# A change to a kernel

A Trainium2 kernel in raw Bass. Each change is traced through the code before it is run; then its result is given, and at the end why.

## The inputs

The reference program's inputs, by name, type and shape:

~~~text
x: float32 [32, 32, 512]
ctx_1024: float32 [32, 257, 512]
mask_1x1xSxS2_ik0: int32 [1, 1, 32, 257]
L0_xattn_Wq: float32 [512, 512]
L0_xattn_bq: float32 [512]
L0_xattn_Wk: float32 [512, 512]
L0_xattn_bk: float32 [512]
L0_xattn_Wv: float32 [512, 512]
L0_xattn_bv: float32 [512]
L0_xattn_Wo: float32 [512, 512]
L0_xattn_bo: float32 [512]
L0_attn_Wq: float32 [512, 512]
L0_attn_bq: float32 [512]
L0_attn_Wk: float32 [512, 512]
L0_attn_bk: float32 [512]
L0_attn_Wv: float32 [512, 512]
L0_attn_bv: float32 [512]
L0_ffn_W1: float32 [8, 512, 2048]
L0_ffn_W2: float32 [8, 2048, 512]
L0_ffn_Wg: float32 [512, 8]
L0_ffn_bg: float32 [8]
~~~

## The kernel

This version passes the check below. Parts that the changes do not touch are left out, as marked.

~~~python
from contextlib import ExitStack
from itertools import count
import concourse.bass as bass
from concourse import mybir
F32 = mybir.dt.float32
F16 = mybir.dt.float16
I32 = mybir.dt.int32
U32 = mybir.dt.uint32
ALU = mybir.AluOpType
ACT = mybir.ActivationFunctionType
AX_X = mybir.AxisListType.X
P = 128
B, S, D = 32, 32, 512
# ... lines 14 to 16 left out
KC = D // P
HC = P // DK
T = B * S
NT = T // P
PB = 2
STEPS = B // PB
# ... lines 23 to 25 left out
LAST_ROWS = 4 * PB * (D // P)
LM = 256
PAIRS = PB * KC
P_BLOCKS = 2 * KC * LM // P + 1
E, FF = 8, 2048
# ... lines 31 to 39 stand in the diff
PIECES = 8
NF = D // 2
# ... lines 42 to 50 left out
SG = 2.0 ** 6
S2 = 2.0 ** 7
# ... lines 53 to 55 left out
def perceiver_block(nc, i, out):
    ctx = ExitStack()
    with ctx:
        def sem(name):
            return ctx.enter_context(nc.semaphore(name))
        KB = 1024
        arena = ctx.enter_context(nc.sbuf_tensor("arena", [P, 204 * KB // 4], F32))
        banks = [ctx.enter_context(nc.psum_tensor(f"bank{n}", [P, 512], F32)) for n in range(8)]
        BA, BB, BC, BD, BE, BF, BG, BH = banks
        PROJ_BANKS = (BA, BB, BE)
        SCORE_BANKS = (BC, BD, BF, BH)
        HALF = P // 2
# ... lines 68 to 78 left out
        def view(off, shape, dt, parts=P):
# ... lines 80 to 92 left out
            def take(self, shape, dt, parts=P):
                v = view(self.at, shape, dt, parts)
                self.at += -(-size(shape, dt) // 32) * 32
                assert self.at <= self.end, (self.at, self.end)
                return v
        keep = Region(0, 28 * KB)
# ... lines 99 to 123 left out
        ones16 = keep.take([P], F16)
        wg_stage = keep.take([KC, E], F32)
        wg_hl = [keep.take([KC, E], F16) for _ in range(2)]
        bg_bc = keep.take([E], F32)
# ... lines 128 to 134 stand in the diff
        top, top2 = (keep.take([NT], F32) for _ in range(2))
        most = keep.take([1], F32)
        order_key = keep.take([E], F32)
        by_expert_consts = keep.take([4, E], F32)
        key_offset, rank_at, expert_no, cap_of = (by_expert_consts[:, n] for n in range(4))
        counts, expert_rank, sorted_counts, order_f = (keep.take([E], F32) for _ in range(4))
        order = keep.take([E], I32)
        place, pair_table = (keep.take([E, E], F32) for _ in range(2))
        ids_table = keep.take([E, 2, E], F32)
        ids_sum = keep.take([E, 2], F32)
        ids_by_expert = [keep.take([E, 2], F32), keep.take([E, 2], F32, parts=CB), keep.take([E, 2], F32)]
        token_cap = keep.take([NT], F32)
        more_rounds = keep.take([1], I32)
        ids = [keep.take([E, 2], I32), keep.take([E, 2], I32, parts=CB)]
        quarter_ids = keep.take([E, 2], I32)
        quarter_offset = keep.take([2], F32)
# ... lines 151 to 223 left out
        PW = KC * 512
        PIECE = 8 * KB
        e_stage = ([view((172 + 8 * n) * KB, [PW], F32) for n in range(4)]
# ... lines 227 to 233 left out
            return 16 * sum(PARTS[:n]) if isinstance(n, int) else n * 32 - 16 * LEAN
        def fat_before(n):
# ... lines 236 to 247 stand in the diff
        w_hl = [[view(at + n * PIECE // 2, [PW], F16) for n in range(2)] for at in piece_at]
        l2_f = xhat1
# ... lines 250 to 265 left out
        sums_sc recip_done p_hi p_lo q_ready vl_ready pe_waits pv_ps pv_hi pv_free att_copied
        wo_ps x1_done fold_ps fold_hi fold_free wt_sums wt_halves wt_rows ab_split abias_ps abias_done wt_hi wt_lo spec_ps spec_done
# ... lines 268 to 274 stand in the diff
        pv_rows = BG[:].rearrange("p (c b h q) -> p c b h q", b=PB, c=KC, h=2)
        def mixing_of(st):
            k, n = divmod(st - 3, 3)
            return (k, n) if 0 <= k < 3 and n < 2 else None
        def from_zero(count):
            return max(count, 0) if isinstance(count, int) else count
# ... lines 281 to 288 left out
        def _(sp):
# ... lines 290 to 336 left out
            for m in range(STEPS):
# ... lines 338 to 340 left out
                if m == 1:
# ... lines 342 to 344 left out
                    for src, dst in ((i["slot_iota"], slot_iota), (i["tri16"], tri16), (i["ones16"], ones16),
# ... lines 346 to 349 left out
                        sp.dma_start(dst, src).then_inc(s["gate_landed"], 16)
# ... lines 351 to 355 left out
                if m + 3 == STEPS:
                    sp.wait_ge(s["split_lo"], STEPS)
                    for n in range(2):
                        sp.dma_start(dft[n], i["dft16"][n]).then_inc(s["dft_landed"], 16)
# ... lines 360 to 399 stand in the diff
                        expert_pieces(r * E + e, e)
                sp.wait_ge(s["scattered"], 32 * E * ROUNDS - 16 * LEAN)
            sp.wait_ge(s["scattered"], rows_before(E))
        @block.gpsimd
        def _(pool):
# ... lines 405 to 428 left out
                pool.sem_inc(s["pool_waits"], 1)
                g.tensor_tensor(p_last_f[:, js], sm[:, js, LM], recip[:, js], ALU.mult).then_inc(s["last_f32"], 1)
                pool.wait_ge(s["last_f32"], m * 2 + (1 + b))
                pool.sem_inc(s["pool_waits"], 1)
# ... lines 433 to 435 left out
                pool.sem_inc(s["pool_waits"], 1)
# ... lines 437 to 441 left out
                    pool.sem_inc(s["pool_waits"], 1)
# ... lines 443 to 458 left out
                pool.sem_inc(s["pool_waits"], 1)
# ... lines 460 to 468 left out
                pool.sem_inc(s["pool_waits"], 1)
                pool.wait_ge(s["pv_free"], m * 2 + 2)
                pool.sem_inc(s["pool_waits"], 1)
# ... lines 472 to 478 left out
                pool.sem_inc(s["pool_waits"], 1)
# ... lines 480 to 527 left out
            def scatter(n, e):
                for part in range(parts_of(n)):
                    if part == 0 and parts_of(n) == 2:
                        pool.wait_ge(s["y_head"], fat_before(n) + 1)
                    else:
                        pool.wait_ge(s["y_out"], n + 1)
                    pool.sem_inc(s["pool_waits"], 1)
                    g.indirect_dma_start(out=out_rows[part], out_offset=bass.IndirectOffsetOnAxis(
# ... lines 536 to 538 left out
                                         ).then_inc(s["scattered"], 16)
            def gather_tokens(n, e):
                for part in range(parts_of(n)):
                    g.indirect_dma_start(out=x_rows[part], out_offset=None, in_=i["l2_dram"],
                                         in_offset=bass.IndirectOffsetOnAxis(ap=ids[part][:, e, 0:1].bitcast(U32), axis=0)
# ... lines 544 to 552 stand in the diff
                if e > 0:
                    scatter(n - 1, e - 1)
                else:
                    pool.wait_ge(s["x2_stored"], 16)
                for part in range(parts_of(n)):
                    g.indirect_dma_start(out=x2_rows[part], out_offset=None, in_=x2_dram_rows[part],
# ... lines 559 to 568 stand in the diff
                for e in range(E):
                    expert(r * E + e, e)
                scatter(r * E + (E - 1), E - 1)
            pool.wait_ge(s["l2_stored"], 64)
            round_(0, True)
            pool.wait_ge(s["routed"], 1)
            with pool.If(pool.value_load(more_rounds[0:1, 0:1], min_val=0, max_val=1) > 0):
                with pool.Fori(1, ROUNDS) as r:
                    pool.wait_ge(s["scattered"], rows_before(r * E))
                    pool.sem_inc(s["pool_waits"], 1)
                    round_(r)
        @block.scalar
        def _(act):
            a = nc.scalar
            def hi(dst, src, scale):
                return a.activation(dst, src, ACT.Copy, scale=scale)
            def weight_hi(dst, src, landed, scale):
                act.wait_ge(s[landed], 16)
                hi(dst[0], src, scale).then_inc(s["w_hi"], 1)
# ... lines 588 to 678 left out
            def step(st, par, landed, cur=True, nxt=True, mixing=None):
# ... lines 680 to 710 left out
                if st - 2 in OUT_STEPS:
                    n = OUT_STEPS.index(st - 2)
                    act.wait_ge(s[f"wo_landed{n}"], 16)
                    hi(wo[0][:, 2 * n:2 * n + 2], wo_stage, SW).then_inc(s["w_hi"], 1)
                if cur:
                    act.wait_ge(s["att_copied"], from_zero(st * (2 * HC) - 2 * HC))
# ... lines 717 to 730 left out
            for st in range(1, STEPS - 1):
                step(st, st % 2, (st + 1) // 2 * 16 + 16 * (st % 2 == 0), mixing=mixing_of(st))
            step(STEPS - 1, 1, 0, nxt=False)
            step(STEPS, 0, 0, cur=False, nxt=False)
# ... lines 735 to 743 stand in the diff
                if t in LN_GROUPS[5]:
                    act.wait_ge(s["l2_normal"], t - HT + 1)
                else:
                    act.wait_ge(s["ln_out"], 2 * NT + (t + 1 if t < HT else t - 1))
                hi(l2_tile(0, t), l2_f[:, t, :], 1.0).then_inc(s["l2_hi"], 1)
            def gate_transpose_out(t):
                act.wait_ge(s["lt_ps"], t + 1)
                a.activation(l2T[:, t].rearrange("p h c x -> p (h c x)"), (BG, BH)[t % 2][:].bitcast(F16), ACT.Copy
                             ).then_inc(s["lt_done"], 1)
            for n, (m, c, half) in enumerate(SPEC_ORDER):
                if n == 6:
                    tokens_hi(ln1T_tile, NT, 1)
# ... lines 756 to 763 stand in the diff
                if n == 20:
# ... lines 765 to 777 left out
            gate_transpose_out(HT + 1)
# ... lines 779 to 787 stand in the diff
                    act.wait_ge(s["h_lo"], from_zero(n * 8 + k - 3))
                    a.activation(hid_f[k % 4][:, :, slots],
                                 H_BANKS[k % 4][:, 0:2 * CAP].rearrange("p (c x) -> p c x", c=2)[:, :, slots],
# ... lines 791 to 797 stand in the diff
                    elif k == 2:
# ... lines 799 to 811 stand in the diff
                else:
                    with act.Fori(1, E - 1) as e:
                        expert(r * E + e)
                expert(r * E + (E - 1), nxt=False)
            experts(0)
            act.wait_ge(s["routed"], 1)
            with act.If(act.value_load(more_rounds[0:1, 0:1], min_val=0, max_val=1) > 0):
                with act.Fori(1, ROUNDS) as r:
                    act.wait_ge(s["y_ps"], r * (2 * E))
# ... lines 821 to 824 left out
        def _(dve):
            v = nc.vector
            chain = count(1)
            def lo(dst, src, scale, h):
                return v.scalar_tensor_tensor(dst, src, scale, h, ALU.mult, ALU.subtract)
            def variances(ts, scale=1.0):
                for t in ts:
                    last = v.bn_aggr(mean_var[:, t, :], stats[:, t, :])
                last.then_inc(s["chain_dve"], 1)
                dve.wait_ge(s["chain_dve"], next(chain))
                v.tensor_scalar(var_eps[:, ts[0]:ts[-1] + 1], mean_var[:, ts[0]:ts[-1] + 1, 1], EPS, scale, ALU.add,
                                ALU.mult).then_inc(s["ln_var"], 1)
# ... lines 837 to 865 left out
            def query_lo(n):
                half, c = divmod(n, KC)
                cols = slice(half * D, (half + 1) * D)
# ... lines 869 to 1044 left out
            def x1(t):
                dve.wait_ge(s["wo_ps"], t + 1)
                v.scalar_tensor_tensor(x_tok[:, t, :], (BE, BF, BA, BB)[t % 4][:], 1.0 / (SX * SW), x_tok[:, t, :],
                                       ALU.mult, ALU.add).then_inc(s["x1_done"], 1)
# ... lines 1049 to 1053 left out
            last.then_inc(s["chain_dve"], 1)
            dve.wait_ge(s["chain_dve"], next(chain))
# ... lines 1056 to 1062 left out
            last.then_inc(s["chain_dve"], 1)
            dve.wait_ge(s["chain_dve"], next(chain))
            variances(LN_GROUPS[3])
# ... lines 1066 to 1072 stand in the diff
                bs = slice(half * (B // 2), (half + 1) * (B // 2))
                k_, v_ = (spec[m][half][:, 2 * parity:2 * parity + 2] for m in (1, 2))
                by_batch = prod.rearrange("p r (b q) -> p r b q", q=S)
                done = BIND_PRODUCTS[half][parity]
                dve.wait_ge(s["spec_done"], BIND_SPECTRA[half][parity])
                v.tensor_tensor(prod, k_, v_, ALU.mult).then_inc(s["products"], 1)
                dve.wait_ge(s["products"], done + 1)
                v.reduce_sum(bind_sums[:, 0:2, parity, bs], by_batch, AX_X).then_inc(s["products"], 1)
                dve.wait_ge(s["products"], done + 2)
                v.tensor_tensor(prod[:, 0], k_[:, 0], v_[:, 1], ALU.mult)
                v.tensor_tensor(prod[:, 1], k_[:, 1], v_[:, 0], ALU.mult).then_inc(s["products"], 1)
                dve.wait_ge(s["products"], done + 3)
                v.reduce_sum(bind_sums[:, 2:4, parity, bs], by_batch, AX_X).then_inc(s["products"], 1)
                dve.wait_ge(s["products"], done + 4)
# ... lines 1087 to 1090 left out
                if parity == 0:
                    last.then_inc(s["chain_dve"], 1)
                    dve.wait_ge(s["chain_dve"], next(chain))
# ... lines 1094 to 1116 left out
            def x2(t):
# ... lines 1118 to 1121 left out
                v.tensor_tensor(both, both, even.unsqueeze(1).broadcast_to((P, 2, NF)), ALU.add
                                ).then_inc(s["chain_dve"], 1)
                dve.wait_ge(s["chain_dve"], next(chain))
                v.tensor_tensor(both[:, 0], both[:, 0], odd, ALU.add)
                v.tensor_tensor(both[:, 1], both[:, 1], odd, ALU.subtract).then_inc(s["x2_done"], 1)
                dve.wait_ge(s["x2_done"], t + 1)
                return v.bn_stats(stats[:, t, :], x_tok[:, t, :])
# ... lines 1129 to 1142 stand in the diff
            last.then_inc(s["chain_dve"], 1)
            dve.wait_ge(s["chain_dve"], next(chain))
            variances(LN_GROUPS[4], SX ** -2)
            dve.wait_ge(s["wg_split"], 1)
            lo(wg_hl[1], wg_stage, SG, wg_hl[0]).then_inc(s["wg_split"], 1)
# ... lines 1148 to 1151 left out
            for n, (t, u) in ((5, LN_GROUPS[5]), (6, LN_GROUPS[6])):
                x2(t)
                x2(u).then_inc(s["chain_dve"], 1)
                dve.wait_ge(s["chain_dve"], next(chain))
                variances((t, u), SX ** -2)
                if n == 5:
                    dve.wait_ge(s["ln_rstd"], n + 1)
                    v.scalar_tensor_tensor(shift[:, t:u + 1], mean_var[:, t:u + 1, 0], -1.0, rstd[:, t:u + 1],
                                           ALU.mult, ALU.mult).then_inc(s["l2_shift"], 1)
            normalise(6, l2_f)
# ... lines 1162 to 1168 stand in the diff
                return z.unsqueeze(2).broadcast_to((P, NT, E))
            dve.wait_ge(s["logits_ps"], 1)
            v.scalar_tensor_tensor(
                logits, BC[:, 0:NT * E].rearrange("p (t e) -> p t e", e=E), 1.0 / (SX * SG), by_tile(bg_bc),
                ALU.mult, ALU.add).then_inc(s["chain_dve"], 1)
            dve.wait_ge(s["chain_dve"], next(chain))
            v.reduce_max(top, logits, AX_X).then_inc(s["chain_dve"], 1)
            dve.wait_ge(s["chain_dve"], next(chain))
            v.tensor_tensor(is_max, logits, by_expert(top), ALU.is_equal).then_inc(s["chain_dve"], 1)
            dve.wait_ge(s["chain_dve"], next(chain))
            v.tensor_tensor(score, is_max, by_tile(rank_order), ALU.mult).then_inc(s["chain_dve"], 1)
            dve.wait_ge(s["chain_dve"], next(chain))
            v.reduce_max(top2, score, AX_X).then_inc(s["chain_dve"], 1)
# ... lines 1182 to 1195 stand in the diff
                    v.tensor_tensor(perm[:, ts], slot_iota.unsqueeze(1).broadcast_to((P, HT, CAP)),
                                    rank[:, ts].unsqueeze(2).broadcast_to((P, HT, CAP)), ALU.is_equal
                                    ).then_inc(s["perm_done"], 1)
            def first_gathered(c):
                dve.wait_ge(s["first_ps"], c + 1)
                last = v.tensor_copy(xs[:, :, c, :], FIRST_BANKS[c][:, 0:2 * CAP].rearrange("p (z x) -> p z x", z=2))
                if c % 2:
                    last.then_inc(s["xs_done"], 1)
            def gathered(n):
                slots = slice(0, caps_of(n))
                dve.wait_ge(s["xt_ps"], n)
                for z in range(2):
                    v.tensor_copy(xs[:, z, :, slots],
                                  (BG, BH)[z][:].bitcast(F16)[:, 0:KC * CAP].rearrange("p (c x) -> p c x", c=KC)[:, :, slots]
                                  ).then_inc(s["xs_done"], 1)
            def over_pairs(z):
                return z.unsqueeze(1).broadcast_to((P, E, E))
            def along_pairs(z):
                return z.unsqueeze(2).broadcast_to((P, E, E))
            def chained(op):
# ... lines 1216 to 1263 stand in the diff
                    dve.wait_ge(s["y_ps"], n * 2 + 2)
                    v.scalar_tensor_tensor(y_rows[0], BC[:], 1.0 / (S2 * SH), x2_rows[0], ALU.mult, ALU.add
                                           ).then_inc(s["y_out"], 1)
                    return
                dve.wait_ge(s["y_main"], fat_before(n) + 1)
                v.scalar_tensor_tensor(y_rows[0], BC[:], 1.0 / (S2 * SH), x2_rows[0], ALU.mult, ALU.add
                                       ).then_inc(s["y_head"], 1)
                dve.wait_ge(s["y_ps"], n * 2 + 2)
                v.scalar_tensor_tensor(y_rows[1], BD[:, 0:P], 1.0 / (S2 * SH), x2_rows[1], ALU.mult, ALU.add
                                       ).then_inc(s["y_out"], 1)
            def expert(n, prev=True, nxt=True, first=False):
                slots = slice(0, caps_of(n))
                if prev:
                    rows_out(n - 1)
                for k in range(FC // 2):
                    dve.wait_ge(s["h_hi"], n * 8 + k + 1)
                    v.scalar_tensor_tensor(hid_hl[1][:, 2 * k:2 * k + 2, slots], hid_f[k % 4][:, :, slots], SH,
                                           hid_hl[0][:, 2 * k:2 * k + 2, slots], ALU.mult, ALU.subtract
                                           ).then_inc(s["h_lo"], 1)
# ... lines 1283 to 1315 stand in the diff
                    sort_ids(r)
                    for k in range(PIECES - 2):
                        piece_lo(r * E, k)
                    gathered(r * E)
                expert(r * E, prev=False, first=first)
# ... lines 1321 to 1330 left out
            with dve.If(dve.value_load(more_rounds[0:1, 0:1], min_val=0, max_val=1) > 0):
# ... lines 1332 to 1336 left out
                with dve.Fori(1, ROUNDS) as r:
                    v.tensor_scalar(own_rank, own_rank, -float(CAP), None, ALU.add).then_inc(s["ranks_moved"], 1)
                    dve.wait_ge(s["scattered"], rows_before(r * E))
# ... lines 1340 to 1342 left out
        def _(pe):
            m = nc.tensor
            def product(out_ap, pairs):
                pairs = list(pairs)
                for n, (w, x) in enumerate(pairs):
                    last = m.matmul(out_ap, w, x, start=(n == 0), stop=(n == len(pairs) - 1))
                return last
# ... lines 1350 to 1436 left out
            def fold(n):
# ... lines 1438 to 1444 left out
                for parity, part, cols in ((0, 0, slice(0, cos_even)), (0, 1, slice(cos_even, NF)),
                                           (1, 1, slice(0, cos_odd)), (1, 0, slice(cos_odd, NF))):
                    w = [u[:, part, c * P:(c + 1) * P] for u in wt[mm][parity]]
                    pairs = [(u, z[:, parity, cols]) for u, z in hl_passes(w, half_dft)]
# ... lines 1449 to 1467 left out
            def step(st, cur=True):
# ... lines 1469 to 1484 left out
                def attention(b):
                    for c in range(KC):
                        pairs = [(v_hl[u][:, b * 2 + kt, c * P:(c + 1) * P], pT[b][:, (z * KC + c) * 2 + kt, :])
                                 for kt in range(2) for u, z in ((0, 0), (0, 1), (1, 0))]
                        pairs.append((vl_cur[:, b * KC + c, :], pT[b][:, P_BLOCKS - 1, :]))
                        cols = slice((c * PB + b) * HALF, (c * PB + b + 1) * HALF)
# ... lines 1491 to 1613 left out
            def keep_clock(times):
                for _ in range(times):
                    m.matmul(BF[:].rearrange("p (c x) -> p c x", c=KC), ones16,
# ... lines 1617 to 1628 stand in the diff
                    for t in ts:
                        last = m.matmul(FIRST_BANKS[c][:, z * CAP:(z + 1) * CAP], l2_tile(z, t)[:, c * P:(c + 1) * P],
# ... lines 1631 to 1638 left out
            def slot_ids(r):
                pe.wait_ge(s["own_done"], 1)
# ... lines 1641 to 1657 left out
            def last_slots(cs):
                for c in cs:
                    w = [z.rearrange("p (f d) -> p f d", f=KC) for z in w_hl[4 + c]]
                    for g in range(KC):
                        f = c * KC + g
                        for u, z in ((0, 0), (1, 0), (0, 1)):
                            for j in range(KC):
                                last = m.matmul(BD[j * CB:(j + 1) * CB, 0:P], hid_hl[z][:, f, P:CAP],
                                                w[u][:, g, j * P:(j + 1) * P],
                                                start=(f == 0 and u + z == 0), stop=(f == FC - 1 and z == 1))
                last.then_inc(s["y_ps"], 1)
            def expert(n, nxt=True, first=False):
# ... lines 1670 to 1676 stand in the diff
                        w = [z.rearrange("p (c f) -> p c f", c=KC) for z in w_hl[k // 2]]
                        last = product(H_BANKS[k % 4][:, f * CAP:f * CAP + cap],
                                       [(w[u][:, c, at:at + P], xs[:, z, c, 0:cap]) for c in range(KC)
                                        for u, z in ((0, 0), (0, 1), (1, 0))])
                    last.then_inc(s["h_ps"], 1)
                    if first and k == 1:
                        slot_ids(0)
                pe.wait_ge(s["y_out"], n)
                for c in range(KC):
                    pe.wait_ge(s["e_lo"], n * 8 + 5 + c)
                    w = [z.rearrange("p (f d) -> p f d", f=KC) for z in w_hl[4 + c]]
                    for g in range(KC):
                        f = c * KC + g
                        if f % 2 == 0:
                            pe.wait_ge(s["h_lo"], n * 8 + f // 2 + 1)
                        for u, z in ((0, 0), (1, 0), (0, 1)):
                            last = m.matmul(BC[:], hid_hl[z][:, f, 0:P], w[u][:, g, :],
                                            start=(f == 0 and u + z == 0), stop=(f == FC - 1 and z == 1))
                    if c == KC - 1 and parts == 2:
                        last.then_inc(s["y_main"], 1)
                    if c % 2 and parts == 2:
                        last_slots((c - 1, c))
                    elif c % 2:
                        last.then_inc(s["y_ps"], 1)
                    if nxt and c == (1 if first else 0):
                        token_transposes(n + 1)
# ... lines 1703 to 1721 left out
              + [(m, 2 * a + r, 1) for ms in ((1, 2), (0,)) for a in range(2) for m in ms for r in range(2)])
BIND_SPECTRA = ((4, 10), (16, 20))
# ... lines 1724 to 1730 stand in the diff
LN_GROUPS = [range(HT), range(HT, NT)] * 2 + [range(HT), range(HT, HT + 2), range(HT + 2, NT)]
def host_constants():
# ... lines 1733 to 1743 left out
    hi = fs.astype(np.float16)
# ... lines 1745 to 1754 left out
    half_hi = half.astype(np.float16)
    mid_row = np.zeros((P, h + 2), np.float16)
    mid_row[0, :h + 1] = SW * (np.arange(h + 1) % 2)
    return {
# ... lines 1759 to 1766 left out
        "tri16": np.triu(np.ones((P, P), np.float16), 1),
        "ones16": np.ones((P, P), np.float16),
# ... lines 1769 to 1775 stand in the diff
    }
def lay_out(x, ctx_1024, mask_1x1xSxS2_ik0, L0_xattn_Wq, L0_xattn_bq, L0_xattn_Wk, L0_xattn_bk, L0_xattn_Wv,
# ... lines 1778 to 1821 left out
~~~

## The check

Each version is built for the chip and then run in the instruction-level simulator with its race detector on. The run must end, and the outputs must be finite and agree with the reference within bounds. A version can fail by a data race, a semaphore race, a deadlock, NaN or inf, wrong values, a read of memory that it has not written, or a refusal by the build. The simulator fills memory that was never written with NaN and refuses most reads of bytes that still belong to an earlier tile. The race detector takes semaphore waits and drains, with what follows from them, as order. Queue order serves between TensorE's matmuls and transposes, except in the row-tile case below; on another engine it does not order a compute instruction's write after an earlier compute instruction's read, whatever the distance. It also counts as data races, when nothing orders them, two engines on one PSUM bank and 32-partition quadrant, reads included; two matmuls from different row tiles of one tiling mode into one bank and quadrant; and two Pool instructions in which different Q7 cores both read or both write the same 16 partitions, the cores being counted from each operand's start partition. A wait on an engine's compute instruction covers its earlier compute instructions. Most reads of SBUF or PSUM bytes last written under another tensor's name are refused, padding included.

## Change 1, to the kernel above

~~~diff
--- before.py
+++ after.py
@@ -31,9 +31,9 @@
 FC = FF // P
 CAP = 160
 CB = CAP - P
-CAPS = (160, 160, 160, 160, 136, 112, 136, 120)
-STATIC = 2
-RANK_AT = (0, 1, 2, 3, 4, 7, 5, 6)
+CAPS = (160, 160, 144, 136, 120, 136, 112, 88)
+HALVED = 2
+RANK_AT = (0, 1, 2, 3, 5, 4, 6, 7)
 PARTS = [2 if cap > P else 1 for cap in CAPS]
 LEAN = PARTS.count(1)
 ROUNDS = 1 - (min(CAPS) - T) // CAP
@@ -128,7 +128,7 @@
         rank_order = keep.take([E], F32)
         tok_ids = keep.take([NT, 2], F16)
         own_ids = keep.take([NT, E, 2], F16)
-        own_rank = keep.take([NT], F32)
+        own_rank, first_rank = (keep.take([NT], F32) for _ in range(2))
         id_offset = keep.take([2], F32)
         logits, is_max, score, slot_of = (keep.take([NT, E], F32) for _ in range(4))
         onehot16 = keep.take([NT, E], F16)
@@ -236,12 +236,11 @@
             return sum(z == 2 for z in PARTS[:n]) if isinstance(n, int) else n - LEAN
         def is_first(n):
             return isinstance(n, int) and n == 0
-        def piece_stage(n, k):
-            return k % 4 if is_first(n) else k
-        def piece_landed(n, k):
-            if is_first(n):
-                return 16 * (k // 4) + 16
-            return n * 16 + 32 if k < 4 else n * 16
+        def piece_landed(n):
+            return n * 16 + 16
+        def halves(z, k):
+            by_row = z.rearrange("p (c f) -> p c f", c=KC)
+            return [by_row[:, :, h * 2 * P:(h + 1) * 2 * P] for h in range(2)][k]
         assert wo_off + 3 * PIECE <= dft_off and after_spec + PIECE <= 172 * KB
         piece_at = [wo_off, wo_off + PIECE, wo_off + 2 * PIECE, after_spec,
                     wf_off, wf_off + PIECE, wf_off + 2 * PIECE, dft_off]
@@ -268,7 +267,7 @@
         products unbound irfft_ps x2_done chain_dve chain_pool pool_waits
         gate_landed l2_shift l2_normal x2_stored l2_stored x_rows_landed own_done xt_ps ids_taken ids_sorted ids_ps wg_split l2_hi l2_lo lt_ps lt_done logits_ps onehot_done rank_ps count_ps routed
         e_landed0 e_landed1 e_landed2 e_landed3 e_landed4 e_landed5 e_landed6 e_landed7 e_hi e_lo perm_done first_ps xs_done h_ps gelu_done h_hi h_lo
-        y_ps y_main y_head y_out ids_done rows_landed scattered ranks_moved""".split()
+        y_ps y_main y_head y_out ordered half_landed0 half_landed1 half_hi half_lo rows_landed scattered ranks_moved""".split()
         s = {n: sem(n) for n in names}
         def proj_bank(n):
             return PROJ_BANKS[n % 3]
@@ -360,40 +359,36 @@
                         sp.dma_start(half_dft[n], i["half_dft16"][n]).then_inc(s["dft_landed"], 16)
                     sp.dma_start(mid_row, i["mid_row"]).then_inc(s["dft_landed"], 16)
                     sp.dma_start(idft, i["idft"]).then_inc(s["idft_landed"], 16)
-            def load_piece(n, e, k):
+            def load_piece(e, k):
                 src = i["w1"] if k < 4 else i["w2"]
-                at = piece_stage(n, k)
-                sp.dma_start(e_stage[at], src[bass.ds(e * 4 + k % 4, 1)].rearrange("a p x -> p (a x)")
-                             ).then_inc(s[f"e_landed{at}"], 16)
-            sp.wait_ge(s["fold_ps"], 3 * KC)
-            sp.wait_ge(s["pv_free"], STEPS * PB)
-            for k in range(PIECES - 1):
-                sp.wait_ge(s["e_lo"], from_zero(k - 3))
-                load_piece(0, 0, k)
+                sp.dma_start(e_stage[k], src[bass.ds(e * 4 + k % 4, 1)].rearrange("a p x -> p (a x)")
+                             ).then_inc(s[f"e_landed{k}"], 16)
+            def load_halves(e, k):
+                src = i["w1"][bass.ds(e * 4 + k, 1)].rearrange("a p x -> p (a x)")
+                for h, name in enumerate((f"half_landed{k}", f"e_landed{k}")):
+                    sp.dma_start(halves(e_stage[k], h), halves(src, h)).then_inc(s[name], 16)
             l2_rows = i["l2_dram"].rearrange("(h t p) (n d) -> h n p t d", h=2, p=P, n=2)
             for half in range(2):
                 sp.wait_ge(s["l2_lo"], half * HT + HT)
                 for n in range(2):
                     sp.dma_start(l2_rows[half, n], l2_hl[half][n]).then_inc(s["l2_stored"], 16)
-            sp.wait_ge(s["e_lo"], PIECES - 4)
-            load_piece(0, 0, PIECES - 1)
             sp.wait_ge(s["x2_done"], NT)
             sp.dma_start(i["x2_dram"].rearrange("(t p) d -> p t d", p=P), x_tok).then_inc(s["x2_stored"], 16)
-            for k in range(PIECES):
-                if k < 4:
-                    sp.wait_ge(s["e_lo"], k + 5)
-                if k == 4:
-                    sp.wait_ge(s["l2_stored"], 64)
-                    sp.wait_ge(s["xs_done"], 2)
-                load_piece(1, 1, k)
             def expert_pieces(n, at):
                 e = sp.value_load(order[0:1, bass.ds(at, 1)], min_val=0, max_val=E - 1)
                 for k in range(PIECES):
                     sp.wait_ge(s["e_lo"], n * PIECES + (k - 7))
-                    load_piece(n, e, k)
+                    load_piece(e, k)
+            sp.wait_ge(s["ordered"], 1)
+            first = sp.value_load(order[0:1, 0:1], min_val=0, max_val=E - 1)
+            for k in range(HALVED):
+                load_halves(first, k)
+            for k in range(HALVED, PIECES):
+                load_piece(first, k)
+            sp.wait_ge(s["l2_stored"], 64)
+            with sp.Fori(1, E) as e:
+                expert_pieces(e, e)
             sp.wait_ge(s["routed"], 1)
-            with sp.Fori(2, E) as e:
-                expert_pieces(e, e)
             with sp.If(sp.value_load(more_rounds[0:1, 0:1], min_val=0, max_val=1) > 0):
                 with sp.Fori(1, ROUNDS) as r:
                     with sp.Fori(0, E) as e:
@@ -544,9 +539,6 @@
                                          ).then_inc(s["x_rows_landed"], 16)
             def expert(n, e):
                 if e + 1 < E:
-                    if is_first(n - e) and e + 1 == STATIC:
-                        pool.wait_ge(s["ids_sorted"], 9)
-                        pool.sem_inc(s["pool_waits"], 1)
                     pool.wait_ge(s["xt_ps"], n)
                     pool.sem_inc(s["pool_waits"], 1)
                     gather_tokens(n + 1, e + 1)
@@ -559,10 +551,7 @@
                                          in_offset=bass.IndirectOffsetOnAxis(ap=row_ids[part][:, e, 0:1].bitcast(U32), axis=0)
                                          ).then_inc(s["rows_landed"], 16)
             def round_(r, first=False):
-                if first:
-                    pool.wait_ge(s["ids_done"], 1)
-                else:
-                    pool.wait_ge(s["ids_sorted"], r * 9 + 9)
+                pool.wait_ge(s["ids_sorted"], r * 9 + 9)
                 pool.sem_inc(s["pool_waits"], 1)
                 if not first:
                     gather_tokens(r * E, 0)
@@ -735,9 +724,12 @@
             act.wait_ge(s["abias_ps"], 1)
             hi(dft_bias, BG[:, 0:KC * 4].rearrange("p (c m) -> p c m", c=KC), 1.0 / (SW * SW)).then_inc(s["abias_done"], 1)
             def piece_hi(n, k):
-                at = piece_stage(n, k)
-                act.wait_ge(s[f"e_landed{at}"], piece_landed(n, k))
-                hi(w_hl[k][0], e_stage[at], SG if k < 4 else S2).then_inc(s["e_hi"], 1)
+                act.wait_ge(s[f"e_landed{k}"], piece_landed(n))
+                hi(w_hl[k][0], e_stage[k], SG if k < 4 else S2).then_inc(s["e_hi"], 1)
+            def halves_hi(k):
+                for h, (landed, done) in enumerate(((f"half_landed{k}", "half_hi"), (f"e_landed{k}", "e_hi"))):
+                    act.wait_ge(s[landed], 16)
+                    hi(halves(w_hl[k][0], h), halves(e_stage[k], h), SG).then_inc(s[done], 1)
             tokens_hi(ln1T_tile, NT, 0)
             act.wait_ge(s["abias_done"], 1)
             def l2_split(t):
@@ -756,8 +748,6 @@
                 act.wait_ge(s["spec_ps"], n + 1)
                 a.activation(spec[m][half][:, c, :], (BC, BD)[n % 2][:], ACT.Identity,
                              bias=dft_bias[:, c, m:m + 1], scale=1.0 / (SX * SF)).then_inc(s["spec_done"], 1)
-                if n in EARLY_PIECES:
-                    piece_hi(0, EARLY_PIECES.index(n))
                 if n == 18:
                     act.wait_ge(s["gate_landed"], 16 * 10)
                     hi(wg_hl[0], wg_stage, SG).then_inc(s["wg_split"], 1)
@@ -779,9 +769,9 @@
             l2_split(HT + 3)
             gate_transpose_out(HT + 2)
             gate_transpose_out(HT + 3)
-            for k in range(4, PIECES - 2):
-                piece_hi(0, k)
-            def expert(n, prev=True, nxt=True):
+            for k in range(HALVED):
+                halves_hi(k)
+            def expert(n, prev=True, nxt=True, first=False):
                 slots = slice(0, caps_of(n))
                 for k in range(FC // 2):
                     act.wait_ge(s["h_ps"], n * 8 + k + 1)
@@ -791,7 +781,10 @@
                                  ACT.Gelu_apprx_tanh, scale=1.0 / (SX * SG)).then_inc(s["gelu_done"], 1)
                     act.wait_ge(s["gelu_done"], n * 8 + k + 1)
                     hi(hid_hl[0][:, 2 * k:2 * k + 2, slots], hid_f[k % 4][:, :, slots], SH).then_inc(s["h_hi"], 1)
-                    if k == 0:
+                    if first:
+                        if k % 2 == 0:
+                            piece_hi(0, HALVED + k // 2)
+                    elif k == 0:
                         if prev:
                             act.wait_ge(s["y_ps"], n * 2)
                         piece_hi(n, PIECES - 2)
@@ -799,13 +792,16 @@
                         piece_hi(n, PIECES - 1)
                     elif nxt and k % 2 and k > 1:
                         piece_hi(n + 1, k // 2 - 1)
+                for k in range(HALVED + 4, PIECES) if first else ():
+                    piece_hi(0, k)
                 if nxt:
-                    piece_hi(n + 1, 3)
+                    for k in range(0 if first else 3, 4):
+                        piece_hi(n + 1, k)
                     act.wait_ge(s["y_ps"], n * 2 + 1)
                     piece_hi(n + 1, 4)
                     piece_hi(n + 1, 5)
             def experts(r):
-                expert(r * E, prev=False)
+                expert(r * E, prev=False, first=is_first(r))
                 if is_first(r):
                     for e in range(1, E - 1):
                         expert(e)
@@ -1066,7 +1062,11 @@
             normalise(3, xhat1)
             def piece_lo(n, k):
                 dve.wait_ge(s["e_hi"], n * 8 + k + 1)
-                lo(w_hl[k][1], e_stage[piece_stage(n, k)], SG if k < 4 else S2, w_hl[k][0]).then_inc(s["e_lo"], 1)
+                lo(w_hl[k][1], e_stage[k], SG if k < 4 else S2, w_hl[k][0]).then_inc(s["e_lo"], 1)
+            def halves_lo(k):
+                for h, (ready, done) in enumerate((("half_hi", "half_lo"), ("e_hi", "e_lo"))):
+                    dve.wait_ge(s[ready], k + 1)
+                    lo(halves(w_hl[k][1], h), halves(e_stage[k], h), SG, halves(w_hl[k][0], h)).then_inc(s[done], 1)
             rr, ii, ri, ir = (bind_sums[:, n] for n in range(4))
             a1, a2, b2 = (lhs_bind[:, n] for n in range(3))
             def bind(half, parity):
@@ -1129,14 +1129,11 @@
             def l2_lo(t):
                 dve.wait_ge(s["l2_hi"], t + 1)
                 v.tensor_tensor(l2_tile(1, t), l2_f[:, t, :], l2_tile(0, t), ALU.subtract).then_inc(s["l2_lo"], 1)
-            piece_lo(0, 0)
             bind(0, 0)
             tokens_lo(ln1T_tile, NT, range(HT, NT))
             unbind(0, 0)
-            piece_lo(0, 1)
             bind(0, 1)
             unbind(0, 1)
-            piece_lo(0, 2)
             bind(1, 0)
             for t in range(HT):
                 last = x2(t)
@@ -1162,7 +1159,6 @@
             dve.wait_ge(s["l2_lo"], HT + 2)
             for t in LN_GROUPS[6]:
                 l2_lo(t)
-            piece_lo(0, 3)
             def by_tile(z):
                 return z.unsqueeze(1).broadcast_to((P, NT, E))
             def by_expert(z):
@@ -1182,14 +1178,6 @@
             dve.wait_ge(s["chain_dve"], next(chain))
             v.tensor_tensor(onehot16, score, by_expert(top2), ALU.is_equal).then_inc(s["onehot_done"], 1)
             dve.wait_ge(s["onehot_done"], 1)
-            v.tensor_tensor(own_ids, onehot16.unsqueeze(3).broadcast_to((P, NT, E, 2)),
-                            tok_ids.unsqueeze(2).broadcast_to((P, NT, E, 2)), ALU.mult).then_inc(s["own_done"], 1)
-            dve.wait_ge(s["rank_ps"], 1)
-            v.scalar_tensor_tensor(slot_of, BD[:, 0:NT * E].rearrange("p (t e) -> p t e", e=E), 1.0, onehot16,
-                                   ALU.add, ALU.mult).then_inc(s["chain_dve"], 1)
-            dve.wait_ge(s["chain_dve"], next(chain))
-            v.reduce_max(own_rank, slot_of, AX_X).then_inc(s["chain_dve"], 1)
-            dve.wait_ge(s["chain_dve"], next(chain))
             def slots(rank):
                 for half in range(2):
                     ts = slice(half * HT, (half + 1) * HT)
@@ -1216,48 +1204,55 @@
                 op.then_inc(s["chain_dve"], 1)
                 dve.wait_ge(s["chain_dve"], next(chain))
             def expert_order():
-                chained(v.scalar_tensor_tensor(order_key, counts, float(E), key_offset, ALU.mult, ALU.add))
+                dve.wait_ge(s["count_ps"], 1)
+                chained(v.scalar_tensor_tensor(order_key, BE[:, 0:E], float(E), key_offset, ALU.mult, ALU.add))
                 chained(v.tensor_tensor(pair_table, over_pairs(order_key), along_pairs(order_key), ALU.is_gt))
                 chained(v.reduce_sum(expert_rank, pair_table, AX_X))
                 chained(v.tensor_tensor(place, along_pairs(rank_at), over_pairs(expert_rank), ALU.is_equal))
                 chained(v.tensor_tensor(pair_table, place, over_pairs(expert_no), ALU.mult))
                 chained(v.reduce_sum(order_f, pair_table, AX_X))
-                v.tensor_copy(order, order_f)
+                v.tensor_copy(order, order_f).then_inc(s["ordered"], 1)
+            def own_slots():
+                dve.wait_ge(s["rank_ps"], 1)
+                chained(v.scalar_tensor_tensor(slot_of, BD[:, 0:NT * E].rearrange("p (t e) -> p t e", e=E), 1.0, onehot16,
+                                               ALU.add, ALU.mult))
+                chained(v.tensor_tensor(score, slot_of, by_tile(place[:, 0]), ALU.mult))
+                chained(v.reduce_max(first_rank, score, AX_X))
+                slots(first_rank)
+                v.tensor_copy(counts, BE[:, 0:E])
+                v.tensor_tensor(own_ids, onehot16.unsqueeze(3).broadcast_to((P, NT, E, 2)),
+                                tok_ids.unsqueeze(2).broadcast_to((P, NT, E, 2)), ALU.mult).then_inc(s["own_done"], 1)
+                chained(v.reduce_max(own_rank, slot_of, AX_X))
+            def missed():
                 chained(v.tensor_tensor(pair_table, place, over_pairs(counts), ALU.mult))
                 chained(v.reduce_sum(sorted_counts, pair_table, AX_X))
                 chained(v.tensor_tensor(sorted_counts, sorted_counts, cap_of, ALU.subtract))
                 chained(v.reduce_max(most, sorted_counts, AX_X))
                 v.tensor_scalar(more_rounds, most, 0.0, None, ALU.is_gt).then_inc(s["routed"], 1)
             def sort_ids(r):
-                at = STATIC if is_first(r) else 0
                 dve.wait_ge(s["ids_taken"], r + 1)
                 for n, (table, of) in enumerate(zip((ids[0], ids[1], quarter_ids), ids_by_expert)):
                     parts = CB if n == 1 else P
-                    pairs = (parts, E - at, 2, E)
-                    v.tensor_tensor(ids_table[0:parts, at:],
+                    pairs = (parts, E, 2, E)
+                    v.tensor_tensor(ids_table[0:parts],
                                     of.rearrange("p e n -> p n e").unsqueeze(1).broadcast_to(pairs),
-                                    place[0:parts, at:].unsqueeze(2).broadcast_to(pairs), ALU.mult
+                                    place[0:parts].unsqueeze(2).broadcast_to(pairs), ALU.mult
                                     ).then_inc(s["ids_sorted"], 1)
                     dve.wait_ge(s["ids_sorted"], r * 9 + (3 * n + 1))
-                    v.reduce_sum(ids_sum[0:parts, at:], ids_table[0:parts, at:], AX_X).then_inc(s["ids_sorted"], 1)
+                    v.reduce_sum(ids_sum[0:parts], ids_table[0:parts], AX_X).then_inc(s["ids_sorted"], 1)
                     dve.wait_ge(s["ids_sorted"], r * 9 + (3 * n + 2))
-                    v.tensor_copy(table[:, at:], ids_sum[0:parts, at:]).then_inc(s["ids_sorted"], 1)
+                    v.tensor_copy(table, ids_sum[0:parts]).then_inc(s["ids_sorted"], 1)
                     if n < 2:
                         dve.wait_ge(s["ids_sorted"], r * 9 + (3 * n + 3))
             def take_ids(r):
                 dve.wait_ge(s["ids_ps"], r + 1)
-                def numbers(dst, n):
-                    cols = slice(0, 2 * n)
-                    v.tensor_tensor(dst[0][:, 0:n], BH[:, 0:2 * E][:, cols].rearrange("p (e n) -> p e n", n=2),
-                                    id_offset.unsqueeze(1).broadcast_to((P, n, 2)), ALU.add)
-                    v.tensor_tensor(dst[1][:, 0:n], BH[0:CB, 2 * E:4 * E][:, cols].rearrange("p (e n) -> p e n", n=2),
-                                    id_offset[0:CB].unsqueeze(1).broadcast_to((CB, n, 2)), ALU.add)
-                    return v.scalar_tensor_tensor(dst[2][:, 0:n],
-                                                  BH[:, 2 * E:4 * E][:, cols].rearrange("p (e n) -> p e n", n=2), float(KC),
-                                                  quarter_offset.unsqueeze(1).broadcast_to((P, n, 2)), ALU.mult, ALU.add)
-                if is_first(r):
-                    numbers((ids[0], ids[1], quarter_ids), STATIC).then_inc(s["ids_done"], 1)
-                numbers(ids_by_expert, E).then_inc(s["ids_taken"], 1)
+                v.tensor_tensor(ids_by_expert[0], BH[:, 0:2 * E].rearrange("p (e n) -> p e n", n=2),
+                                id_offset.unsqueeze(1).broadcast_to((P, E, 2)), ALU.add)
+                v.tensor_tensor(ids_by_expert[1], BH[0:CB, 2 * E:4 * E].rearrange("p (e n) -> p e n", n=2),
+                                id_offset[0:CB].unsqueeze(1).broadcast_to((CB, E, 2)), ALU.add)
+                v.scalar_tensor_tensor(ids_by_expert[2], BH[:, 2 * E:4 * E].rearrange("p (e n) -> p e n", n=2), float(KC),
+                                       quarter_offset.unsqueeze(1).broadcast_to((P, E, 2)), ALU.mult, ALU.add
+                                       ).then_inc(s["ids_taken"], 1)
             def rows_out(n):
                 dve.wait_ge(s["rows_landed"], rows_before(n + 1))
                 if parts_of(n) == 1:
@@ -1283,33 +1278,40 @@
                     if first and k == 2:
                         take_ids(0)
                     if first and k == 4:
-                        expert_order()
-                    if first and k == 6:
                         sort_ids(0)
-                    if k == 0:
+                    if first and k == 7:
+                        missed()
+                    if first:
+                        if k % 2 == 0:
+                            piece_lo(0, HALVED + k // 2)
+                    elif k == 0:
                         piece_lo(n, PIECES - 2)
                     elif k == 2:
                         piece_lo(n, PIECES - 1)
                     elif nxt and k == 3:
                         piece_lo(n + 1, 0)
+                for k in range(HALVED + 4, PIECES) if first else ():
+                    piece_lo(0, k)
                 if nxt:
-                    for k in range(1, 4):
+                    for k in () if first else range(1, 4):
                         piece_lo(n + 1, k)
                 if nxt:
+                    if first:
+                        piece_lo(n + 1, 0)
                     gathered(n + 1)
+                    for k in range(1, 4) if first else ():
+                        piece_lo(n + 1, k)
                     for k in range(4, PIECES - 2):
                         piece_lo(n + 1, k)
             def round_(r, first):
                 if first:
-                    slots(slot_of[:, :, 0])
-                    dve.wait_ge(s["count_ps"], 1)
-                    v.tensor_copy(counts, BE[:, 0:E]).then_inc(s["chain_dve"], 1)
-                    dve.wait_ge(s["chain_dve"], next(chain))
-                    piece_lo(0, 4)
+                    expert_order()
+                    own_slots()
                     for c in range(KC):
                         first_gathered(c)
+                    for k in range(HALVED):
+                        halves_lo(k)
                     slots(own_rank)
-                    piece_lo(0, 5)
                 else:
                     slots(own_rank)
                     take_ids(r)
@@ -1617,12 +1619,12 @@
                              ones16.unsqueeze(1).broadcast_to((P, KC, P)), start=True, stop=True)
             keep_clock(WAIT_FILLERS[0])
             pe.wait_ge(s["onehot_done"], 1)
+            product(BE[:, 0:E], [(ones16, onehot16[:, k, :]) for k in range(NT)]).then_inc(s["count_ps"], 1)
             m.matmul(BD[:, 0:NT * E], tri16, onehot16.rearrange("p t e -> p (t e)"), start=True, stop=False)
             for k in range(NT - 1):
                 last = m.matmul(BD[:, (k + 1) * E:NT * E].rearrange("p (t e) -> p t e", e=E), ones16,
                                 onehot16[:, k:k + 1, :].broadcast_to((P, NT - 1 - k, E)), start=False, stop=(k == NT - 2))
             last.then_inc(s["rank_ps"], 1)
-            product(BE[:, 0:E], [(ones16, onehot16[:, k, :]) for k in range(NT)]).then_inc(s["count_ps"], 1)
             def first_gather():
                 keep_clock(WAIT_FILLERS[1])
                 def gather(c, z, ts):
@@ -1670,7 +1672,10 @@
                 cap, parts = caps_of(n), parts_of(n)
                 pe.wait_ge(s["xs_done"], n * 2 + 2)
                 for k in range(FC // 2):
-                    pe.wait_ge(s["e_lo"], n * 8 + k // 2 + 1)
+                    if first and k % 2 == 0 and k // 2 < HALVED:
+                        pe.wait_ge(s["half_lo"], k // 2 + 1)
+                    else:
+                        pe.wait_ge(s["e_lo"], n * 8 + k // 2 + 1)
                     pe.wait_ge(s["gelu_done"], from_zero(n * 8 + k - 3))
                     for f in range(2):
                         at = (2 * k + f) % 4 * P
@@ -1724,7 +1729,6 @@
 UNBIND_SPECTRA = ((6, 12), (22, 24))
 BIND_PRODUCTS = ((0, 6), (12, 16))
 UNBIND_PRODUCTS = ((4, 10), (20, 22))
-EARLY_PIECES = (1, 7, 13, 19)
 WAIT_FILLERS = (4, 5)
 OUT_STEPS = (10, 12)
 FILLERS = 11
@@ -1769,7 +1773,7 @@
         "rank_order": np.tile(np.arange(E, 0, -1, dtype=np.float32), (P, 1)),
         "tok_ids": np.stack([np.arange(T), np.arange(T) - 2 * T], 1).reshape(NT, P, 2).swapaxes(0, 1).astype(np.float16),
         "id_offset": np.tile(np.array([0, 2 * T], np.float32), (P, 1)),
-        "by_expert": np.tile(np.array([[E - e + (T * E * (STATIC - e) * 2 if e < STATIC else 0) for e in range(E)],
+        "by_expert": np.tile(np.array([[E - e for e in range(E)],
                                        RANK_AT, range(E), CAPS], np.float32), (P, 1, 1)),
         "quarter_offset": np.stack([np.arange(P) // CB, np.arange(P) // CB + 2 * T * KC], 1).astype(np.float32),
         "diag": np.tile(np.eye(PAIRS, dtype=np.float32), (LAST_ROWS // PAIRS, 1)),
~~~

### Trace

1. The diff, hunk by hunk:
   - Constants: `CAPS` and `RANK_AT` change; `STATIC` goes, `HALVED = 2` comes. `PARTS` becomes 2,2,2,2,1,2,1,1 and `LEAN` 3.
   - `keep` gains `first_rank` (NT floats, 32 bytes).
   - `piece_stage` goes: piece k always uses `e_stage[k]`. `piece_landed(n)` is `n * 16 + 16`. `halves` views half a piece.
   - Semaphores: `ordered`, `half_landed0/1`, `half_hi`, `half_lo` come; `ids_done` goes.
   - SP: the early loads and the static expert-1 loads go; all loads follow `ordered`.
   - Pool: every round waits for `ids_sorted`.
   - ACT: early pieces go; `halves_hi` comes; expert 0 gets a new piece schedule.
   - DVE: `halves_lo`, early `expert_order`, `own_slots`, `missed`, a full `sort_ids` and a simpler `take_ids`.
   - PE: the count product into `BE` moves before the rank product into `BD`; `half_lo` waits come.
   - Host: `EARLY_PIECES` and the static key offset go.

2. Caps. Is capacity consistent? Ranks 0 to 7 map to 160, 160, 144, 136, 136, 120, 112, 88. `ROUNDS` = 1 - (88-1024)//160 = 7. The waits derive from `PARTS`: `rows_before(8)` = 16*13 = 208, and 8*32-16*3 = 208. Closed.

3. `halves`. A piece is `[4, 512]`; h selects 256 columns of each c. PE at k = 0 reads columns 0 to 255 (half 0), k = 1 reads 256 to 511, and k = 2 is half 0 of piece 1. The waits agree: `half_lo` 1, `e_lo` 1, `half_lo` 2, `e_lo` 2. The two DMAs use separate semaphores, each reaching 16 once for expert 0, so no increment is shared. Expert 1 waits `e_landed0` at 32. Closed.

4. ACT for expert 0. `halves_hi(0)` and `(1)` bring `e_hi` to 2. k = 0, 2, 4, 6 give pieces 2, 3, 4, 5; after the loop come 6 and 7, so `e_hi` is 8. Then pieces 0 to 3 of expert 1, `y_ps` at 1, then 4 and 5. Expert 1 continues with 6 and 7 and, at k = 3, 5, 7, pieces 0 to 2 of expert 2. The order is unbroken. ACT overwrites `w_hl[0..3]` after `h_ps` 8, when PE has read them. Closed.

5. DVE for expert 0, and deadlock. PE at k = 4 waits `e_lo` 3; `piece_lo(0, 2)` runs after `h_hi` 1. PE at k = 6 waits 4, given after `h_hi` 3. For w2, `e_lo` 5 and 6 come at DVE k = 4 and 6, then 7 and 8 after the loop, before `gathered(1)`. PE transposes tokens at c = 1, which needs gathered rows, which need `ids_sorted` 9, given at DVE k = 4. `take_ids(0)` at k = 2 waits for `ids_ps`, sent from PE k = 1. No cycle. `piece_lo(1, 0)` needs `e_hi` 9, which needs SP's expert-1 load after `e_lo` 1. Closed.

6. Routing values and banks. `expert_order` reads `BE[:, 0:E]` after `count_ps`, while PE may write `BD`: different banks. `order` is released by `ordered` before SP's `value_load`. `place[:, 0]` is the mask of the first expert, so `first_rank` holds its 1-based slot or 0. `score` is overwritten after `onehot_done`, behind its reader. `counts` is copied before the waited `reduce_max`, and a wait covers earlier instructions of that engine. `own_ids` precedes `own_done`. These values have the same form as in the old `slot_of[:, :, 0]` route. Closed.

7. `sort_ids` and Pool. All E places are now sorted and `ids` is fully written before `ids_sorted` 9. Pool waits 9 before using any ids, so dropping `ids_done` loses nothing. `ids[1]` has CB partitions and `ids_sum[0:parts]` matches. Closed.

8. Stages 0 to 3. The old loads waited for `fold_ps` and `pv_free`. `ordered` is DVE work after `logits_ps`, far downstream of both the fold and the last attention step. The old tenants of 172 to 204 KB appear released. Closed as far as the lines show.

9. Stages 4 to 7. Before, expert 0 used `k % 4` and never touched them. Their first use was the static expert-1 load, with
   `if k == 4: sp.wait_ge(s["l2_stored"], 64); sp.wait_ge(s["xs_done"], 2)`.
   `l2_stored` 64 means the four DMAs out of `l2_hl` have finished reading; `xs_done` 2 means PE's first gather, which reads `l2_tile(z, t)` and `perm`, has been copied out. Both are release events of the token halves. Now `load_piece(first, k)` for k = 2 to 7 follows only `ordered`; `l2_stored` is waited for after those loads, and `xs_done` on SP nowhere.

10. Does anything imply these events? `expert_order()` runs before `own_slots()`, so `ordered` precedes `slots(first_rank)`, hence `perm_done`, hence the gather's matmuls. When SP issues the load of piece 4, PE has yet to read `l2_tile`. For the stores, SP waits only on `l2_lo` before issuing them, and nothing on SP waits for their end first. The Trainium skill's DMA page states that two DMAs on one queue are not ordered and that only the completion semaphore gives order. So neither event is ordered with the new loads.

11. Do stages 4 to 7 overlay `l2_hl`? Their addresses are in lines left out. Could the old waits serve something else? By k = 4, `e_lo` 8 had already been waited for, and in the old DVE order it lies behind `first_gathered`, so `xs_done` was redundant there. A wait at exactly the first use of stage 4, naming the two readers of the token halves, fits an overlay, as does expert 0's former confinement to four stages. The diff moves neither `e_stage` nor `l2_hl`. The printed lines make the overlay likely, not certain. Against it: `l2_stored` kept just before expert 1 would guard nothing in the stages that expert 0 had not already overwritten.

12. Later loads. Expert 1 piece k waits `e_lo` k+1, which covers ACT's and DVE's reads of `e_stage[k]`, both halves included. Closed.

13. Weighing. Counts, values and waits of the new schedule close. One place stays open and is met first: the loads of expert 0's pieces 4 to 7 into stages formerly held back until the l2 stores and first gather were done. If the overlay holds, the DMA writes race with the stores' reads and with PE's reads on every schedule, and the detector would report it before any wrong value. The forecast is a data race, with doubt left by the unseen addresses.

Verdict before the run: it fails with a data race (chance of passing: 36 in 100).

### Result

The version failed with a data race.

~~~text
RaceCondition: Single-core race (core 0)
WRITE(arena) without proper synchronization with prior op READ(arena) which is PE instruction #5157, but this WRITE is only synchronized with PE instructions through #5143. The current op is SDMA packets on HWDGE queue of SP (qSPDynamicHW) engines 0,1,2,3,4,5,6,7,8,9,10,11,12,13,14,15 (#121 on engine 0).
Prior Instruction I-7374 :  PE Matmult wait:S[perm_done]>=1 out=[dt.float32@bank6_set:[[512, 128], [1, 160]]] in=[dt.float16@arena_set+10368:[[104448, 128], [1, 160]], dt.float16@arena_set+22528:[[104448, 128], [1, 128]]] start_tensor_calc=True stop_tensor_calc=False tile_size=(128, 128) tile_position=(0, 0) 
Current Instruction I-336 :  SP DMACopy out=[dt.float32@arena_set+11264:[[52224, 128], [1, 2048]], R64[SP_bcreg0_lo:SP_bcreg0_hi]] in=[dt.float32@in_w2_set:R[SP_tmp_324][[2048, 128], [1, 2048]], R64[SP_bcreg0_lo:SP_bcreg0_hi]] queue=qSPDynamicHW mode=Copy oob_is_err=True cce_op=AluOpType.bypass single_packet=False ant_dge_precooked=True  update:S[e_landed6]+=16
~~~

## Trying a fix

Steps 9 to 11 found this. The SP write signalling `e_landed6` covers the float32 arena from 11264, byte 45056; PE #5157 reads float16 from 22528, the same byte. SP is ordered only through #5143. The loads of stages 4 to 7 need both former release waits.

~~~diff
--- before.py
+++ after.py
@@ -385,6 +385,8 @@
                 load_halves(first, k)
             for k in range(HALVED, PIECES):
+                if k == 4:
+                    sp.wait_ge(s["l2_stored"], 64)
+                    sp.wait_ge(s["xs_done"], 2)
                 load_piece(first, k)
-            sp.wait_ge(s["l2_stored"], 64)
             with sp.Fori(1, E) as e:
                 expert_pieces(e, e)
~~~

`xs_done` 2 follows all four `first_gathered` copies, hence PE's token reads; `l2_stored` 64 covers the stores. Neither needs a piece above 3, so no wait cycle appears, and later `xs_done` increments follow the counted ones on DVE. Pieces 0 to 3 still load straight after `ordered`. The remaining risk is another overlay in left-out addresses, or a fault in the new expert 0 schedule that this race hid. Chance of passing: 77 in 100.

The patched version passed the check.

The run confirms that the two waits remove the reported race, with no deadlock; the patched version was not run on a chip. The patch cures the fault but may add more order than needed: "The loads of stages 4 to 7 need both" guesses at left-out addresses, as the message shows stage 6. The message names only PE's read, so it does not show that the loads need `l2_stored` as well as `xs_done`. The patch gives up overlap of pieces 4 and 5 with stores and gather. `k == 6` is another place.

## Why change 1 failed

The deciding rule, in the message and the code, is that a DMA overwrite needs an order after the read. In the earlier kernel expert 0 stayed in stages 0 to 3, and the waits in the `k == 4` branch stood before the first load of any later stage. A chip is exposed too: the Trainium skill calls engines unsynchronised, so weights could replace tokens mid-gather. Not run.

The trace in hindsight. Steps 9 and 10 decided it. Step 10 says that when piece 4 is issued PE "has yet to read" the tiles; the code shows only that no order exists. Step 13's "pieces 4 to 7" is wider than the message, which names piece 6; the patched version also holds back pieces 4 and 5, so its pass does not show that they need it. Step 11 guessed the overlay from the old waits, with the addresses left out; the message settles it for stage 6, and stage 7 is likely the same. Steps 10 and 13 go too far on the token stores. Within one queue of one DMA engine a later packet's write comes after an earlier packet's read, so the loads on SP's queue can race with the stores' reads only where the packets of the same bytes run on different DMA engines. The message shows no such race, and the patched version waits for the stores too. Steps 6 and 8 also lean on left-out lines.

To carry over. When a change moves the first load into a reused buffer earlier, list the waits that stood before the old first load and find which of them guard a use of the old bytes, including reads by another engine. Each such use must be ordered before the new load, for example by the new trigger or by a wait put back.
